# A change to a kernel

A Trainium2 kernel in raw Bass. Each change is traced through the code before it is run; then its result is given, and at the end why.

## The inputs

From the reference program:

~~~python
kernel_name = 'mk_sandwich_d1_jaxref_r8_ecb6a4'
~~~

The reference program's inputs, by name, type and shape:

~~~text
L0_attn_x: float32 [16, 256, 256]
L0_attn_in_proj_w: float32 [1288, 256]
L0_attn_conv_w: float32 [768, 4]
L0_attn_conv_b: float32 [768]
L0_attn_dt_bias: float32 [8]
L0_attn_A_log: float32 [8]
L0_attn_D: float32 [8]
L0_attn_norm_w: float32 [512]
L0_attn_out_proj_w: float32 [256, 512]
L0_ffn_gate_w: float32 [64, 256]
L0_ffn_w_gate: float32 [64, 176, 256]
L0_ffn_w_up: float32 [64, 176, 256]
L0_ffn_w_down: float32 [64, 256, 176]
L0_ffn_sh_gate: float32 [352, 256]
L0_ffn_sh_up: float32 [352, 256]
L0_ffn_sh_down: float32 [256, 352]
~~~

## The kernel

This version passes the check below. Parts that the changes do not touch are left out, as marked.

~~~python
from contextlib import ExitStack
import numpy as np
import concourse.bass as bass
from concourse import mybir
FP32 = mybir.dt.float32
BF16 = mybir.dt.bfloat16
I32 = mybir.dt.int32
U32 = mybir.dt.uint32
ALU = mybir.AluOpType
ACT = mybir.ActivationFunctionType
AX = mybir.AxisListType
P = 128
NB, SEQ, DM = 16, 256, 256
NT = NB * SEQ
TPB = SEQ // P
KD = DM // P
DI, DS, NH, HD, KW = 512, 128, 8, 64, 4
CD = DI + 2 * DS
CT = CD // P
XT = DI // P
CB, CC = XT, XT + 1
DIN = 2 * DI + 2 * DS + NH
NE, TOPK, FE, FS = 64, 6, 176, 352
CAP = 2 * ((NT * TOPK + NE - 1) // NE)
CAPT = CAP // P
MAIN = 3
WIDE = MAIN + 1
WR = WIDE * P
TAIL = CAPT - WIDE
F1 = FE - P
UO = 64
GW = 2 * P + UO + F1
FT = (FS + P - 1) // P
F2 = FS - (FT - 1) * P
NSLOT = NE * CAP
NQ = NE * CAPT // P
SKIP = 1 << 20
EPS = 1e-5
LOW = -1e30
PER = dict(
# ... lines 41 to 43 left out
                e_T_ps=KD, e_G_ps=3, e_tail=1, e_D_ps=2, s_U_ps=3, s_D_ps=1),
    scalar=dict(a_xT=1, a_conv0=CT, a_act=1, a_z=TPB, a_sp=3,
                b_edge=2, b_exp=TPB * NH, b_xs=TPB, b_st=1, d_ss=TPB, d_yT=TPB, c_hT=2, p_exp=2 * TPB,
                e_xTa=1, e_silu=2, e_eoa=1, s_silu=2),
    vector=dict(n_stats=5, n_norm=TPB, a_conv=(KW - 1) * CT, a_dtx=1, a_dt=2,
                b_small=4, b_xdt=3, b_m1=1, b_y=4, d_ms=1, d_ao=7, d_aon=TPB, d_h=5, d_hn=TPB,
                c_top=9, p_slot=17, e_xTv=1, e_hid=2, e_eov=1, s_hid=2, s_acc=20),
    gpsimd=dict(n_rstd=1, b_m0=1, b_skip=TPB, b_yg=TPB, d_rms=1, d_rs=1, d_x1=TPB, d_hrs=1,
                e_gidx=1, e_sidx=1, s_rs=1, s_out=TPB),
)
ROUND = {name: k for per in PER.values() for name, k in per.items()}
CREDIT = 2
def build(nc, T):
    ctx = ExitStack()
    with ctx:
        def sb(name, shape, dt=FP32, stack=ctx):
            return stack.enter_context(nc.sbuf_tensor(name, shape, dt))
        def sem(name):
            return ctx.enter_context(nc.semaphore(name))
        def pair(name):
            return [sem(name + "0"), sem(name + "1")]
        S = {name: sem(name) for name in ROUND}
        ld_x0, ld_x1, ld_w, ld_small, ld_c = (sem("ld_" + n) for n in "x0 x1 w small c".split())
        st_table, st_h, ld_table = sem("st_table"), pair("st_h"), sem("ld_table")
        sc_table, ld_gu, ld_dn, ga_x, sc_y, ld_y, st_out = (
            pair(n) for n in "sc_table ld_gu ld_dn ga_x sc_y ld_y st_out".split())
        const_pool, const_dve, const_act = sem("const_pool"), sem("const_dve"), sem("const_act")
        tick_sp, tick_pool, tick_dve = sem("tick_sp"), sem("tick_pool"), sem("tick_dve")
        cnt_ps, cnt_sb, tab_ps, tab_sb = sem("cnt_ps"), sem("cnt_sb"), sem("tab_ps"), sem("tab_sb")
        y_zero, y_ready = sem("y_zero"), sem("y_ready")
        ga_w, sc_w, w_idx = pair("ga_w"), pair("sc_w"), sem("w_idx")
# ... lines 75 to 77 left out
        hT_all = sb("hT_all", [P, KD, NT])
        w_all = sb("w_all", [P, NT // P * TOPK])
# ... lines 80 to 83 left out
        wsu = sb("wsu", [P, KD, 2 * FS])
        wsd = sb("wsd", [P, FT, DM])
# ... lines 86 to 90 left out
        pa = ExitStack()
        def sa(name, shape, dt=FP32):
            return sb(name, shape, dt, pa)
        tri = sa("tri", [P, P])
        tri_strict = sa("tri_strict", [P, P], BF16)
        ones16 = sa("ones16", [P, P], BF16)
        ident16 = sa("ident16", [P, P], BF16)
        mask4 = sa("mask4", [P, NH // 2 * P], BF16)
        cnt = sa("cnt", [P, NE])
        cnt16 = sa("cnt16", [P, NE], BF16)
        win = sa("win", [P, KD, DIN])
        wo = sa("wo", [P, XT, DM])
        wg = sa("wg", [P, KD, NE])
        convp = sa("convp", [P, CT, KW + 1])
        normw = sa("normw", [P, XT])
# ... lines 106 to 113 left out
        a_st, a_mv, a_ve, a_rs = sa("a_st", [P, TPB, 6]), sa("a_mv", [P, TPB, 2]), sa("a_ve", [P, TPB]), sa("a_rs", [P, TPB])
        xn = sa("xn", [P, TPB, DM])
        xT = sa("xT", [P, KD, SEQ])
        acc = sa("acc", [P, CT, SEQ])
        xbc = [sa(f"xbc{i}", [P, CT, SEQ]) for i in range(2)]
        zs = [sa(f"zs{i}", [P, TPB, DI]) for i in range(2)]
        dtx, dta, dte, dtl = (sa(n, [P, TPB, NH]) for n in "dtx dta dte dtl".split())
        dt = [sa(f"dt{i}", [P, TPB, NH]) for i in range(2)]
# ... lines 122 to 125 left out
        BT = sa("BT", [P, P])
        M = sa("M", [P, TPB, NH, P])
# ... lines 128 to 147 left out
        pb = ExitStack()
        def sbb(name, shape, dt=FP32):
            return sb(name, shape, dt, pb)
        tab = sbb("tab", [P, NQ, P, 2])
        xg = [sbb(f"xg{i}", [P, WIDE, DM]) for i in range(2)]
        xgT = [sbb(f"xgT{i}", [P, KD, WR]) for i in range(2)]
        g_idx = [sbb(f"g_idx{i}", [P, WIDE], I32) for i in range(2)]
# ... lines 155 to 159 left out
        t_xgT, t_sg, t_hd = (sbb(n, [P, 2, TAIL * P]) for n in "t_xgT t_sg t_hd".split())
        t_gi, t_si = sbb("t_gi", [P, TAIL], I32), sbb("t_si", [P, TAIL], I32)
        dummy = [sbb(f"dummy{i}", [P, 2]) for i in range(2)]
        s_sg, s_hd = sbb("s_sg", [P, FT, SEQ]), sbb("s_hd", [P, FT, SEQ])
        yb = [sbb(f"yb{i}", [P, TPB, TOPK, DM]) for i in range(2)]
        wb = sbb("wb", [P, TPB, TOPK])
        cacc, cn = sbb("cacc", [P, TPB, DM]), sbb("cn", [P, TPB, DM])
        c_st, c_mv, c_ve, c_rs = sbb("c_st", [P, TPB, 6]), sbb("c_mv", [P, TPB, 2]), sbb("c_ve", [P, TPB]), sbb("c_rs", [P, TPB])
        fin = [sbb(f"fin{i}", [P, TPB, DM]) for i in range(2)]
        pb.close()
        bank = [ctx.enter_context(nc.psum_tensor(f"bank{i}", [P, 512], FP32)) for i in range(8)]
        h_dram = nc.dram_tensor("h_rows", [NT, DM], FP32, kind="Internal").ap()
        table = nc.dram_tensor("slot_table", [NSLOT, 2], FP32, kind="Internal").ap()
        y_rows = nc.dram_tensor("y_rows", [NT * TOPK, DM], FP32, kind="Internal").ap()
        def start(eng, which):
            for name, k in PER[which].items():
                eng.sem_inc(S[name], CREDIT * k)
        def hold(eng):
            if eng is nc.gpsimd:
                eng.sem_inc(tick_pool, 1)
            elif eng is nc.sync:
                eng.sem_inc(tick_sp, 1)
        def hold_dve(i):
            if not isinstance(i, int):
                nc.vector.sem_inc(tick_dve, 1)
        def wait(eng, s, value):
            if isinstance(value, int) and value == 0:
                return
            eng.wait_ge(s, value)
            if not isinstance(value, int):
                hold(eng)
        def need(eng, name, i, n=None):
            if isinstance(i, int):
                if i < 0:
                    return
                if name[0] in "nabdcp":
                    i = min(i, NB - 1)
            k = ROUND[name]
            wait(eng, S[name], i * k + ((k if n is None else n) + CREDIT * k))
        def pipeline(eng, items, lags, work, peel=0):
            lo = max(lags) + max(lags) % 2 + peel
            hi = items + min(lags)
            hi -= (hi - lo) % 2
            def at(m, par, n=None):
                out = []
                for lag in lags:
                    q = par - lag
                    on = n is None or 0 <= n - lag < items
                    out.append((m * 2 + q, m + q // 2, q % 2) if on else None)
                return out
            for n in range(min(lags), lo):
                work(*at(n // 2, n % 2, n))
            with eng.Fori(lo // 2, hi // 2) as m:
                for par in range(2):
                    work(*at(m, par))
            for n in range(hi, items + max(lags)):
                work(*at(n // 2, n % 2, n))
        def count_of(eng, e):
            return eng.value_load(cnt_i[0:1, bass.ds(e, 1)])
        def counters(eng, *names):
            regs = [eng.alloc_register(n) for n in names]
            for reg in regs:
                eng.reg_mov(reg, 0)
            return regs
        def phase_a_over(eng):
            eng.wait_ge(cnt_sb, 3)
            for q in range(2):
                eng.wait_ge(sc_table[q], NB // 2 * TPB * TOPK * 16)
                eng.wait_ge(st_h[q], (NB // 2 + 1) * 16)
        block = ctx.enter_context(nc.Block())
        @block.sync
        def _(sp):
# ... lines 232 to 247 left out
            def load_gate_up(e, m, par):
                need(sp, "e_G_ps", e - 2)
                need(sp, "e_tail", e - 2)
                sp.dma_start(we[par][:, 0:KD * GW], T["we"][bass.ts(e, P), 0:KD * GW]).then_inc(ld_gu[par], 16)
            def load_down(e, m, par):
                need(sp, "e_D_ps", e - 2)
                need(sp, "e_tail", e - 2)
                sp.dma_start(we[par][:, KD * GW:], T["we"][bass.ts(e, P), KD * GW:]).then_inc(ld_dn[par], 16)
                sp.dma_start(we1[par][0:F1, :], T["we1"][bass.ts(e, F1), :]).then_inc(ld_dn[par], 16)
# ... lines 257 to 259 left out
            def store_h(b):
                if b:
                    need(sp, "d_hn", b[0])
                    sp.dma_start(h_dram[bass.ts(b[0], SEQ), :].rearrange("(t p) d -> p t d", p=P), h[:]
                                 ).then_inc(st_h[b[2]], 16)
# ... lines 265 to 280 left out
                    load_down(m * 2 + par - 1, m - 1 + par, 1 - par)
            load_down(NE - 1, NE // 2 - 1, 1)
            def load_y(b, m, par):
                need(sp, "s_acc", b - 2, 12)
                sp.dma_start(yb[par][:], y_rows[bass.ts(b, SEQ * TOPK), :].rearrange(
                    "(t p k) d -> p t k d", p=P, k=TOPK)).then_inc(ld_y[par], 16)
            def store_out(b, m, par):
                need(sp, "s_out", b)
                sp.dma_start(T["out"][bass.ts(b, SEQ), :].rearrange("(t p) d -> p t d", p=P), fin[par][:]
                             ).then_inc(st_out[par], 16)
# ... lines 291 to 306 left out
        def _(pool):
# ... lines 308 to 338 left out
            pool.iota(pay[1][:, :, 1].rearrange("p (t k) -> p t k", t=TPB),
                      pattern=[[P * TOPK, TPB], [1, TOPK]], base=-SEQ * TOPK, channel_multiplier=TOPK,
                      allow_small_or_imprecise_dtypes=True).then_inc(const_pool, 1)
            pool.wait_ge(const_dve, 3)
            pool.wait_ge(st_table, 16)
            def scatter_slots(f, part):
                for k in range(part * 3, part * 3 + 3):
                    pool.indirect_dma_start(
                        table, bass.IndirectOffsetOnAxis(ap=slot_i[f[2]][:, k:k + 1], axis=0),
                        pay[f[2]][:, k, :], None, bounds_check=NSLOT - 1, oob_is_err=False
                    ).then_inc(sc_table[f[2]], 16)
            def rows(n, b, d, f):
                if f:
                    need(pool, "p_slot", f[0])
                    scatter_slots(f, 0)
                if n:
                    need(pool, "n_stats", n[0])
                    need(pool, "n_norm", n[0] - 1)
                    pool.tensor_tensor(a_rs[:], a_ve[:], neghalf[:], ALU.pow).then_inc(S["n_rstd"], 1)
                if f:
                    scatter_slots(f, 1)
                if d:
                    need(pool, "d_ms", d[0])
                    pool.tensor_tensor(rms[:], ms[:], neghalf[:], ALU.pow).then_inc(S["d_rms"], 1)
                if b:
                    need(pool, "b_small", b[0])
                    need(pool, "b_exp", b[0], NH)
                    pool.tensor_tensor(M[:, 0], M[:, 0], Gm[:, 0:1, :].to_broadcast([P, NH, P]), ALU.mult
                                       ).then_inc(S["b_m0"], 1)
                if f:
                    scatter_slots(f, 2)
                if b:
                    need(pool, "b_y", b[0] - 1)
                    for t in range(TPB):
                        need(pool, "b_xs", b[0], t + 1)
                        pool.tensor_tensor(skip[:, t], xs[:, t], Dx[:].rearrange("p h d -> p (h d)"), ALU.mult
                                           ).then_inc(S["b_skip"], 1)
                if d:
                    need(pool, "d_ao", d[0])
                    pool.tensor_tensor(b_rst[:], b_ve[:], neghalf[:], ALU.pow).then_inc(S["d_rs"], 1)
                    for t in range(TPB):
                        need(pool, "d_aon", d[0], t + 1)
                        xrow = x_all[:, bass.ts(d[0] * TPB + t, DM)]
                        pool.tensor_tensor(xrow, xrow, aon[:, t], ALU.add).then_inc(S["d_x1"], 1)
                    need(pool, "d_h", d[0])
                    pool.tensor_tensor(h_rst[:], h_ve[:], neghalf[:], ALU.pow).then_inc(S["d_hrs"], 1)
                if f:
                    scatter_slots(f, 3)
                if b:
                    for t in range(TPB):
                        need(pool, "b_y", b[0], 1 if t == 0 else 4)
                        pool.tensor_tensor(yg[:, t], yg[:, t], zs[b[2]][:, t], ALU.mult).then_inc(S["b_yg"], 1)
# ... lines 391 to 401 left out
            def load(to, idx, j, done):
                pool.indirect_dma_start(to[:, j, :], None, h_dram,
                                        bass.IndirectOffsetOnAxis(ap=idx[:, j:j + 1], axis=0),
                                        bounds_check=NT - 1, oob_is_err=False).then_inc(done, 16)
            def gather(e, m, par):
                need(pool, "e_T_ps", e - 2)
                pool.tensor_copy(g_idx[par][:], tok_idx[:, bass.ds(e * CAPT, WIDE)]).then_inc(S["e_gidx"], 1)
                need(pool, "e_gidx", e)
                for j in range(MAIN):
                    load(xg[par], g_idx[par], j, ga_x[par])
                n = count_of(pool, e)
                with pool.If(n > MAIN * P):
                    load(xg[par], g_idx[par], MAIN, ga_w[par])
                pool.sem_inc(tick_pool, 1)
            def gather_tail(e):
                n = count_of(pool, e)
                with pool.If(n > WR):
                    r = pool.snap(n_ga)
                    wait(pool, t_T_ps, r + 1)
                    pool.tensor_copy(t_gi[:], tok_idx[:, bass.ds(e * CAPT + WIDE, TAIL)]).then_inc(t_idx, 1)
                    wait(pool, t_idx, r + pool.snap(n_sc) + 1)
                    for j in range(TAIL):
                        load(t_xg, t_gi, j, t_ga)
                    pool.reg_add(n_ga, n_ga, 1)
                pool.sem_inc(tick_pool, 1)
# ... lines 427 to 429 left out
                pool.tensor_copy(s_idx[par][:], row_idx[:, bass.ds(e * CAPT, WIDE)]).then_inc(S["e_sidx"], 1)
                need(pool, "e_sidx", e)
                def store(src, idx, j, done):
                    pool.indirect_dma_start(y_rows, bass.IndirectOffsetOnAxis(ap=idx[:, j:j + 1], axis=0),
                                            src[:, j, :], None, bounds_check=NT * TOPK - 1, oob_is_err=False
                                            ).then_inc(done, 16)
# ... lines 436 to 451 left out
            def expert_rows(g, t, d):
                if d:
                    scatter(*d)
                if g:
                    gather(*g)
                if t:
                    gather_tail(t[0])
            pipeline(pool, NE, [0, 2, 5], expert_rows, peel=2)
            pool.sem_inc(const_pool, 1)
            def finish(b):
                if b:
                    need(pool, "s_acc", b[0], 18)
                    pool.tensor_tensor(c_rs[:], c_ve[:], neghalf[:], ALU.pow).then_inc(S["s_rs"], 1)
                    wait(pool, st_out[b[2]], (b[1] + 1) * 16)
                    for t in range(TPB):
                        need(pool, "s_acc", b[0], 19 + t)
                        pool.tensor_tensor(fin[b[2]][:, t], cn[:, t], x_all[:, bass.ts(b[0] * TPB + t, DM)],
                                           ALU.add).then_inc(S["s_out"], 1)
            pipeline(pool, NB, [1], finish)
        @block.tensor
        def _(pe):
            start(pe, "tensor")
            def mm(out, lhsT, rhs, first=True, last=True):
                return nc.tensor.matmul(out, lhsT, rhs, start=first, stop=last)
            def rotate(out, in_):
                return nc.tensor.transpose(out, in_, ident[:])
            pe.wait_ge(const_pool, 4)
            pe.wait_ge(ld_w, 16)
            pe.wait_ge(ld_small, 80)
            pe.wait_ge(const_dve, 2 + XT)
            def transposed(out, src):
                for k in range(KD):
                    for t in range(TPB):
                        last = rotate(out[:, k * SEQ + t * P:k * SEQ + (t + 1) * P], src[:, t, bass.ts(k, P)])
                return last
            def cumulate(b, t, banks):
                for half in range(2):
                    out = bank[banks[half]]
                    mm(out[:], ident16[:], mask4[:], True, False)
                    for hh in range(NH // 2):
                        at = half * (NH // 2) + hh
                        last = mm(out[:, bass.ts(hh, P)], dA[b[2]][:, t, at:at + 1].to_broadcast([P, P]), tri[:],
                                  False, hh == NH // 2 - 1)
                last.then_inc(S["b_cum_ps"], 1)
            def project(a, k0, out):
                for k in range(k0, k0 + 2):
                    for dd in range(KD):
                        last = mm(out[:, bass.ts(k % 2, SEQ)], win[:, dd, DI + k * P:DI + (k + 1) * P],
                                  xT[:, dd, :], dd == 0, dd == KD - 1)
                last.then_inc(S["a_xbc_ps"], 1)
            def within(b, t, out):
                for hh in range(NH):
                    last = mm(out[:, bass.ts(hh, HD)], M[:, t, hh, :], xdt[:, t, bass.ts(hh, HD)])
                last.then_inc(S["b_yd_ps"], 1)
            def mamba(a, b, d, c, p):
# ... lines 507 to 510 left out
                if b:
                    B = xbc[b[2]]
# ... lines 513 to 597 left out
                if b:
                    need(pe, "b_xdt", b[0])
                    need(pe, "b_small", b[0])
                    need(pe, "a_conv", b[0] + 1, 6)
                    mm(bank[6][:], BT[:], xw[:]).then_inc(S["b_st_ps"], 1)
                    need(pe, "b_m0", b[0])
                    need(pe, "a_conv", b[0] + 1, 12)
                    within(b, 0, bank[5])
                    need(pe, "b_st", b[0])
                    need(pe, "a_conv", b[0] + 1)
                    mm(bank[7][:], B[:, CC, P:2 * P], state[:]).then_inc(S["b_yo_ps"], 1)
                    need(pe, "b_m1", b[0])
                    within(b, 1, bank[6])
            pipeline(pe, NB, [1, 2, 3, 4, 5], mamba)
            need(pe, "p_slot", NB - 1)
            mm(bank[0][:, 0:NE], ones16[:], cnt16[:]).then_inc(cnt_ps, 1)
            phase_a_over(pe)
            pe.wait_ge(ld_table, 16)
            for q in range(NQ):
                for f in range(2):
# ... lines 618 to 621 left out
            n_ga, n_tail = counters(pe, "pe_wide0", "pe_wide1"), counters(pe, "pe_tails")[0]
            def gate_up(par, xT_, at, n, done):
                for k, (col, m) in enumerate(((0, P), (P, P), (2 * P, UO + F1))):
                    for dd in range(KD):
                        last = mm(bank[2 + k][0:m, at:at + n], we[par][:, dd * GW + col:dd * GW + col + m],
                                  xT_[:, dd, at:at + n], dd == 0, dd == KD - 1)
                    if done is not None:
                        last.then_inc(done, 1)
            def down(par, out, hd, j):
                mm(out, hd[:, 0, bass.ts(j, P)], we[par][:, KD * GW:], True, False)
                return mm(out, hd[:, 1, bass.ts(j, P)], we1[par][:], False, True)
# ... lines 633 to 693 left out
            need(pe, "e_eoa", NE - 1)
            need(pe, "e_eov", NE - 1)
            need(pe, "e_hid", NE - 1)
            pe.wait_ge(ld_c, 32)
            def shared(u, d):
                if u:
                    o = 3 * u[2]
                    need(pe, "s_hid", u[0] - 2)
                    cols = bass.ts(u[0], SEQ)
                    for k, parts in enumerate((((0, P), (P, P)), ((FS, P), (FS + P, P)),
                                               ((2 * P, F2), (FS + 2 * P, F2)))):
                        for i, (at, n) in enumerate(parts):
                            for dd in range(KD):
                                last = mm(bank[o + k][0:n, bass.ts(i, SEQ)], wsu[:, dd, at:at + n],
                                          hT_all[:, dd, cols], dd == 0, dd == KD - 1)
                        last.then_inc(S["s_U_ps"], 1)
                if d:
                    need(pe, "s_hid", d[0])
                    need(pe, "s_acc", d[0] - 2, 3)
                    for t in range(TPB):
                        for f in range(FT):
                            n = P if f < FT - 1 else F2
                            last = mm(bank[6 + d[2]][:, bass.ts(t, DM)], s_hd[0:n, f, bass.ts(t, P)],
                                      wsd[0:n, f, :], f == 0, f == FT - 1)
                    last.then_inc(S["s_D_ps"], 1)
            pipeline(pe, NB, [0, 1], shared)
        @block.scalar
        def _(act):
            start(act, "scalar")
# ... lines 723 to 726 left out
            def decays(b, t, banks):
                need(act, "b_cum_ps", b[0], t + 1)
                for hh in range(NH):
                    f(M[:, t, hh, :], bank[banks[hh // 4]][:, bass.ts(hh % 4, P)], ACT.Exp,
                      bias=ncum[:, t, hh:hh + 1]).then_inc(S["b_exp"], 1)
            def last_tap(a, k0, out):
                need(act, "a_xbc_ps", a[0], k0 // 2 + 1)
                for k in range(k0, k0 + 2):
                    f(acc[:, k, :], out[:, bass.ts(k % 2, SEQ)], ACT.Identity,
                      bias=convp[:, k, KW:KW + 1], scale=convp[:, k, KW - 1:KW]).then_inc(S["a_conv0"], 1)
            def mamba(a, b, d, c, p):
# ... lines 738 to 791 left out
                if a:
# ... lines 793 to 801 left out
                    for t in range(TPB):
                        need(act, "a_z_ps", a[0], t + 1)
                        f(zs[a[2]][:, t], bank[2 + t][:], ACT.Silu).then_inc(S["a_z"], 1)
                if b:
                    need(act, "b_st_ps", b[0])
                    need(act, "b_yo_ps", b[0] - 1)
                    f(state[:], bank[6][:], ACT.Copy).then_inc(S["b_st"], 1)
                if a:
                    need(act, "a_conv", a[0])
                    need(act, "b_yo_ps", a[0] - 2)
                    f(xbc[a[2]][:], acc[:], ACT.Silu).then_inc(S["a_act"], 1)
            pipeline(act, NB, [1, 2, 3, 4, 5], mamba)
            phase_a_over(act)
            n_tail, = counters(act, "act_tails")
            act.sem_inc(t_eo, 1)
            def expert(t, g, d):
                if t:
                    need(act, "e_T_ps", t[0], 1)
                    need(act, "e_G_ps", t[0] - 2)
                    f(xgT[t[2]][:, 0, :], bank[0][:], ACT.Copy).then_inc(S["e_xTa"], 1)
                if g:
                    n = count_of(act, g[0])
# ... lines 824 to 837 left out
                if g:
                    with act.If(n > WR):
                        act.wait_ge(t_G_ps, r * 3 + 3)
                        f(t_sg[:, 0, :], bank[2][:, 0:TAIL * P], ACT.Silu).then_inc(t_silu, 1)
                        f(t_sg[0:F1, 1, :], bank[4][0:F1, 0:TAIL * P], ACT.Silu).then_inc(t_silu, 1)
                        act.wait_ge(t_D_ps, r + 1)
                        act.wait_ge(t_free, r + 1)
                        f(t_out[:].rearrange("p j d -> p (j d)"), bank[7][:], ACT.Copy).then_inc(t_eo, 1)
                        act.reg_add(n_tail, n_tail, 1)
                    act.nop()
            pipeline(act, NE, [2, 3, 4], expert, peel=2)
            def shared(u):
                if u:
                    o = 3 * u[2]
                    need(act, "s_hid", u[0] - 1)
                    need(act, "s_U_ps", u[0], 1)
                    f(s_sg[:, 0:2, :].rearrange("p k s -> p (k s)"), bank[o][:], ACT.Silu).then_inc(S["s_silu"], 1)
                    need(act, "s_U_ps", u[0])
                    f(s_sg[0:F2, 2, :], bank[o + 2][0:F2, 0:SEQ], ACT.Silu).then_inc(S["s_silu"], 1)
            pipeline(act, NB, [0], shared)
        @block.vector
        def _(dve):
            start(dve, "vector")
# ... lines 861 to 863 left out
            dve.wait_ge(const_act, 1)
            v.tensor_scalar(negA[:], expA[:], -1.0, None, ALU.mult).then_inc(const_dve, 1)
            v.tensor_copy(Dx[:], hpar[:, 2, :][:, :, None].to_broadcast([P, NH, HD])).then_inc(const_dve, 1)
            for k in range(XT):
                v.tensor_scalar(wo[:, k, :], wo[:, k, :], normw[:, k:k + 1], None, ALU.mult).then_inc(const_dve, 1)
            v.memset(cnt[:], 0.0).then_inc(const_dve, 1)
            v.memset(cnt16[:], 0.0).then_inc(const_dve, 1)
            dve.wait_ge(const_dve, 4 + XT)
            dve.wait_ge(ld_x0, 16)
            def moments(name, n, src, st, mv, ve):
                item, base = name
                hold_dve(base)
                for t in range(TPB):
                    v.bn_stats(out=st[:, t, :], in_=src(t)).then_inc(S[item], 1)
                need(dve, item, base, n + 2)
                hold_dve(base)
                for t in range(TPB):
                    v.bn_aggr(out=mv[:, t, :], in_=st[:, t, :]).then_inc(S[item], 1)
                need(dve, item, base, n + 4)
                v.tensor_scalar(ve[:], mv[:, :, 1], EPS, None, ALU.add).then_inc(S[item], 1)
            def bc(ap, n):
                shape = list(ap.shape) + [n]
                return ap[(slice(None),) * len(ap.shape) + (None,)].to_broadcast(shape)
            def heads(ap):
                return ap.rearrange("p (h d) -> p h d", h=NH)
            def taps(a, k0, out):
                need(dve, "a_conv0", a[0], k0 + 2)
                for s in range(1, KW):
                    for k in range(k0, k0 + 2):
                        if s > 1:
                            need(dve, "a_conv", a[0], k0 * (KW - 1) + (s - 2) * 2 + k % 2 + 1)
                        v.scalar_tensor_tensor(
                            out=acc[:, k, s:], in0=out[:, k % 2 * SEQ:(k % 2 + 1) * SEQ - s],
                            scalar=convp[:, k, KW - 1 - s:KW - s], in1=acc[:, k, s:],
                            op0=ALU.mult, op1=ALU.add).then_inc(S["a_conv"], 1)
# ... lines 899 to 977 left out
                    v.tensor_copy(lg[:].rearrange("p t e -> p (t e)"), bank[4][:, P:P + TPB * NE]).then_inc(S["c_top"], 1)
# ... lines 979 to 993 left out
                    v.tensor_scalar(nmx[:], mx[:, :, 0], -1.0, None, ALU.mult).then_inc(S["c_top"], 1)
                    need(dve, "c_top", c[0], 5)
                    v.tensor_copy(ixf[:], ix[:, :, 0:TOPK]).then_inc(S["c_top"], 1)
# ... lines 997 to 1029 left out
                def nth(i):
                    need(dve, "p_slot", p[0], i)
                def done(ins):
                    ins.then_inc(S["p_slot"], 1)
# ... lines 1034 to 1067 left out
            dve.wait_ge(cnt_ps, 1)
            v.tensor_copy(cnt_i[:, 0:NE], bank[0][:, 0:NE]).then_inc(cnt_sb, 1)
            v.tensor_reduce(out=cnt[:, 0:1], in_=bank[0][:, 0:NE], axis=AX.X, op=ALU.max).then_inc(cnt_sb, 1)
            dve.wait_ge(cnt_sb, 2)
            v.tensor_copy(cnt_i[:, NE:NE + 1], cnt[:, 0:1]).then_inc(cnt_sb, 1)
            phase_a_over(dve)
            dve.wait_ge(tab_ps, 2 * NQ)
            for q in range(NQ):
                v.tensor_copy(tok_idx[:, bass.ts(q, P)], bank[0][:, bass.ts(q, P)]).then_inc(tab_sb, 1)
# ... lines 1077 to 1079 left out
            def expert(t, g, d):
                if t:
                    need(dve, "e_T_ps", t[0])
                    need(dve, "e_G_ps", t[0] - 2)
                    v.tensor_copy(xgT[t[2]][:, 1, :], bank[1][:]).then_inc(S["e_xTv"], 1)
                if g:
                    need(dve, "e_D_ps", g[0] - 2)
# ... lines 1087 to 1102 left out
                    v.tensor_copy(eo[d[2]][:, 2, :], bank[6][:, 0:DM]).then_inc(S["e_eov"], 1)
# ... lines 1104 to 1116 left out
                dve.wait_ge(sc_w[i], dve.snap(n_w[i]) * 16 + 16)
                dve.sem_inc(tick_dve, 1)
            dve.sem_inc(w_idx, 1)
            def shared(u, d):
                if u:
                    o = 3 * u[2]
                    need(dve, "s_D_ps", u[0] - 1)
                    need(dve, "s_U_ps", u[0])
                    need(dve, "s_silu", u[0])
                    v.tensor_tensor(s_hd[:, 0:2, :].rearrange("p k s -> p (k s)"),
                                    s_sg[:, 0:2, :].rearrange("p k s -> p (k s)"), bank[o + 1][:], ALU.mult
                                    ).then_inc(S["s_hid"], 1)
                    v.tensor_tensor(s_hd[0:F2, 2, :], s_sg[0:F2, 2, :], bank[o + 2][0:F2, SEQ:2 * SEQ], ALU.mult
                                    ).then_inc(S["s_hid"], 1)
                if d:
                    def nth(n):
                        need(dve, "s_acc", d[0], n)
                    def done(ins):
                        ins.then_inc(S["s_acc"], 1)
                    need(dve, "s_acc", d[0] - 1)
                    done(v.tensor_copy(wb[:].rearrange("p t k -> p (t k)"),
                                       w_all[:, bass.ts(d[0], TPB * TOPK)]))
                    nth(1)
                    wait(dve, ld_y[d[2]], (d[1] + 1) * 16)
                    need(dve, "s_D_ps", d[0])
                    for k in range(TOPK):
                        for t in range(TPB):
                            if k:
                                nth(2 * k + t)
                            prev = cacc[:, t] if k else bank[6 + d[2]][:, bass.ts(t, DM)]
                            done(v.scalar_tensor_tensor(out=cacc[:, t], in0=yb[d[2]][:, t, k, :],
                                                        scalar=wb[:, t, k:k + 1], in1=prev,
                                                        op0=ALU.mult, op1=ALU.add))
                    nth(13)
                    moments(("s_acc", d[0]), 13, lambda t: cacc[:, t], c_st, c_mv, c_ve)
                    need(dve, "s_rs", d[0])
                    need(dve, "s_out", d[0] - 1)
                    for t in range(TPB):
                        done(v.tensor_scalar(cn[:, t], cacc[:, t], c_mv[:, t, 0:1], c_rs[:, t:t + 1],
                                             ALU.subtract, ALU.mult))
            pipeline(dve, NB, [0, 1], shared)
def kernel(**inputs):
    import concourse.bacc as bacc
    from concourse.bass_utils import run_bass_kernel_spmd
    g = {n.removeprefix("L0_"): np.asarray(a) for n, a in inputs.items()}
    def on_partitions(a):
        return np.ascontiguousarray(a.reshape(-1, P, a.shape[-1]).transpose(1, 0, 2))
    gate_t, up_t, down_t = (g[n].transpose(0, 2, 1) for n in ("ffn_w_gate", "ffn_w_up", "ffn_w_down"))
    gu = np.zeros((NE, DM, GW), np.float32)
    gu[:, :, 0:P], gu[:, :, P:2 * P] = gate_t[:, :, 0:P], up_t[:, :, 0:P]
    gu[:, :, 2 * P:2 * P + F1], gu[:, :, 2 * P + UO:] = gate_t[:, :, P:], up_t[:, :, P:]
    gu = gu.reshape(NE, KD, P, GW).transpose(0, 2, 1, 3).reshape(NE, P, KD * GW)
    sd = np.zeros((FT * P, DM), np.float32)
    sd[:FS] = g["ffn_sh_down"].T
    arrays = dict(
        x=np.ascontiguousarray(g["attn_x"].reshape(NT, DM)),
        win=on_partitions(g["attn_in_proj_w"].T),
        wo=on_partitions(g["attn_out_proj_w"].T),
        convp=on_partitions(np.concatenate([g["attn_conv_w"], g["attn_conv_b"][:, None]], axis=1)),
        normw=np.ascontiguousarray(g["attn_norm_w"].reshape(XT, P).T),
        hpar=np.stack([g["attn_dt_bias"], g["attn_A_log"], g["attn_D"]]),
        wg=on_partitions(g["ffn_gate_w"].T),
        wsu=on_partitions(np.concatenate([g["ffn_sh_gate"].T, g["ffn_sh_up"].T], axis=1)),
        wsd=on_partitions(sd),
        we=np.ascontiguousarray(np.concatenate([gu, down_t[:, 0:P, :]], axis=2).reshape(NE * P, -1)),
        we1=np.ascontiguousarray(down_t[:, P:, :].reshape(NE * F1, DM)),
    )
    nc = bacc.Bacc("TRN2", target_bir_lowering=False, num_devices=1)
    T = {n: nc.dram_tensor("in_" + n, a.shape, mybir.dt.from_np(a.dtype), kind="ExternalInput").ap()
         for n, a in arrays.items()}
    T["out"] = nc.dram_tensor("out", (NT, DM), FP32, kind="ExternalOutput").ap()
    build(nc, T)
    r = run_bass_kernel_spmd(nc, [{"in_" + n: a for n, a in arrays.items()}], core_ids=[0])
    return r.results[0]["out"].reshape(NB, SEQ, DM)
~~~

## The check

Each version is built for the chip and then run in the instruction-level simulator with its race detector on. The run must end, and the outputs must be finite and agree with the reference within bounds. A version can fail by a data race, a semaphore race, a deadlock, NaN or inf, wrong values, a read of memory that it has not written, or a refusal by the build. The simulator fills memory that was never written with NaN and refuses most reads of bytes that still belong to an earlier tile.

## Change 1, to the kernel above

~~~diff
--- before.py
+++ after.py
@@ -33,6 +33,8 @@
 FT = (FS + P - 1) // P
 F2 = FS - (FT - 1) * P
 NSLOT = NE * CAP
+EARLY = 8
+OWN = 3
 NQ = NE * CAPT // P
 SKIP = 1 << 20
 EPS = 1e-5
@@ -44,12 +46,13 @@
                 e_T_ps=KD, e_G_ps=3, e_tail=1, e_D_ps=2, s_U_ps=3, s_D_ps=1),
     scalar=dict(a_xT=1, a_conv0=CT, a_act=1, a_z=TPB, a_sp=3,
                 b_edge=2, b_exp=TPB * NH, b_xs=TPB, b_st=1, d_ss=TPB, d_yT=TPB, c_hT=2, p_exp=2 * TPB,
-                e_xTa=1, e_silu=2, e_eoa=1, s_silu=2),
+                e_xTa=1, e_silu=2, e_eoa=1, s_silu=2, s_keep=1,
+                y_wa=1, y_mul=TPB * (TOPK - OWN)),
     vector=dict(n_stats=5, n_norm=TPB, a_conv=(KW - 1) * CT, a_dtx=1, a_dt=2,
                 b_small=4, b_xdt=3, b_m1=1, b_y=4, d_ms=1, d_ao=7, d_aon=TPB, d_h=5, d_hn=TPB,
-                c_top=9, p_slot=17, e_xTv=1, e_hid=2, e_eov=1, s_hid=2, s_acc=20),
+                c_top=9, p_slot=17, e_xTv=1, e_hid=2, e_eov=1, s_hid=2, s_acc=15),
     gpsimd=dict(n_rstd=1, b_m0=1, b_skip=TPB, b_yg=TPB, d_rms=1, d_rs=1, d_x1=TPB, d_hrs=1,
-                e_gidx=1, e_sidx=1, s_rs=1, s_out=TPB),
+                e_gidx=1, e_sidx=1, y_sum=2, s_rs=1, s_out=TPB),
 )
 ROUND = {name: k for per in PER.values() for name, k in per.items()}
 CREDIT = 2
@@ -68,7 +71,7 @@
         sc_table, ld_gu, ld_dn, ga_x, sc_y, ld_y, st_out = (
             pair(n) for n in "sc_table ld_gu ld_dn ga_x sc_y ld_y st_out".split())
         const_pool, const_dve, const_act = sem("const_pool"), sem("const_dve"), sem("const_act")
-        tick_sp, tick_pool, tick_dve = sem("tick_sp"), sem("tick_pool"), sem("tick_dve")
+        tick_sp, tick_pool, tick_dve, tick_act = (sem("tick_" + n) for n in "sp pool dve act".split())
         cnt_ps, cnt_sb, tab_ps, tab_sb = sem("cnt_ps"), sem("cnt_sb"), sem("tab_ps"), sem("tab_sb")
         y_zero, y_ready = sem("y_zero"), sem("y_ready")
         ga_w, sc_w, w_idx = pair("ga_w"), pair("sc_w"), sem("w_idx")
@@ -91,6 +94,10 @@
         pa = ExitStack()
         def sa(name, shape, dt=FP32):
             return sb(name, shape, dt, pa)
+        win = sa("win", [P, KD, DIN])
+        wo = sa("wo", [P, XT, DM])
+        acc = sa("acc", [P, CT, SEQ])
+        xbc = [sa(f"xbc{i}", [P, CT, SEQ]) for i in range(2)]
         tri = sa("tri", [P, P])
         tri_strict = sa("tri_strict", [P, P], BF16)
         ones16 = sa("ones16", [P, P], BF16)
@@ -98,8 +105,6 @@
         mask4 = sa("mask4", [P, NH // 2 * P], BF16)
         cnt = sa("cnt", [P, NE])
         cnt16 = sa("cnt16", [P, NE], BF16)
-        win = sa("win", [P, KD, DIN])
-        wo = sa("wo", [P, XT, DM])
         wg = sa("wg", [P, KD, NE])
         convp = sa("convp", [P, CT, KW + 1])
         normw = sa("normw", [P, XT])
@@ -114,8 +119,6 @@
         a_st, a_mv, a_ve, a_rs = sa("a_st", [P, TPB, 6]), sa("a_mv", [P, TPB, 2]), sa("a_ve", [P, TPB]), sa("a_rs", [P, TPB])
         xn = sa("xn", [P, TPB, DM])
         xT = sa("xT", [P, KD, SEQ])
-        acc = sa("acc", [P, CT, SEQ])
-        xbc = [sa(f"xbc{i}", [P, CT, SEQ]) for i in range(2)]
         zs = [sa(f"zs{i}", [P, TPB, DI]) for i in range(2)]
         dtx, dta, dte, dtl = (sa(n, [P, TPB, NH]) for n in "dtx dta dte dtl".split())
         dt = [sa(f"dt{i}", [P, TPB, NH]) for i in range(2)]
@@ -148,6 +151,8 @@
         pb = ExitStack()
         def sbb(name, shape, dt=FP32):
             return sb(name, shape, dt, pb)
+        s_sg, s_hd = sbb("s_sg", [P, FT, SEQ]), sbb("s_hd", [P, FT, SEQ])
+        kept = sbb("kept", [P, EARLY * TPB * DM])
         tab = sbb("tab", [P, NQ, P, 2])
         xg = [sbb(f"xg{i}", [P, WIDE, DM]) for i in range(2)]
         xgT = [sbb(f"xgT{i}", [P, KD, WR]) for i in range(2)]
@@ -160,9 +165,9 @@
         t_xgT, t_sg, t_hd = (sbb(n, [P, 2, TAIL * P]) for n in "t_xgT t_sg t_hd".split())
         t_gi, t_si = sbb("t_gi", [P, TAIL], I32), sbb("t_si", [P, TAIL], I32)
         dummy = [sbb(f"dummy{i}", [P, 2]) for i in range(2)]
-        s_sg, s_hd = sbb("s_sg", [P, FT, SEQ]), sbb("s_hd", [P, FT, SEQ])
         yb = [sbb(f"yb{i}", [P, TPB, TOPK, DM]) for i in range(2)]
-        wb = sbb("wb", [P, TPB, TOPK])
+        wb, wa = sbb("wb", [P, TPB, TOPK]), sbb("wa", [P, TPB, TOPK])
+        rest = [sbb(f"rest{i}", [P, TPB, DM]) for i in range(2)]
         cacc, cn = sbb("cacc", [P, TPB, DM]), sbb("cn", [P, TPB, DM])
         c_st, c_mv, c_ve, c_rs = sbb("c_st", [P, TPB, 6]), sbb("c_mv", [P, TPB, 2]), sbb("c_ve", [P, TPB]), sbb("c_rs", [P, TPB])
         fin = [sbb(f"fin{i}", [P, TPB, DM]) for i in range(2)]
@@ -196,7 +201,7 @@
                     i = min(i, NB - 1)
             k = ROUND[name]
             wait(eng, S[name], i * k + ((k if n is None else n) + CREDIT * k))
-        def pipeline(eng, items, lags, work, peel=0):
+        def pipeline(eng, items, lags, work, peel=0, first=0):
             lo = max(lags) + max(lags) % 2 + peel
             hi = items + min(lags)
             hi -= (hi - lo) % 2
@@ -205,7 +210,7 @@
                 for lag in lags:
                     q = par - lag
                     on = n is None or 0 <= n - lag < items
-                    out.append((m * 2 + q, m + q // 2, q % 2) if on else None)
+                    out.append((m * 2 + (q + first), m + (q + first) // 2, q % 2) if on else None)
                 return out
             for n in range(min(lags), lo):
                 work(*at(n // 2, n % 2, n))
@@ -281,7 +286,8 @@
                     load_down(m * 2 + par - 1, m - 1 + par, 1 - par)
             load_down(NE - 1, NE // 2 - 1, 1)
             def load_y(b, m, par):
-                need(sp, "s_acc", b - 2, 12)
+                need(sp, "s_acc", b - 2, 7)
+                need(sp, "y_sum", b - 2)
                 sp.dma_start(yb[par][:], y_rows[bass.ts(b, SEQ * TOPK), :].rearrange(
                     "(t p k) d -> p t k d", p=P, k=TOPK)).then_inc(ld_y[par], 16)
             def store_out(b, m, par):
@@ -340,7 +346,6 @@
                       pattern=[[P * TOPK, TPB], [1, TOPK]], base=-SEQ * TOPK, channel_multiplier=TOPK,
                       allow_small_or_imprecise_dtypes=True).then_inc(const_pool, 1)
             pool.wait_ge(const_dve, 3)
-            pool.wait_ge(st_table, 16)
             def scatter_slots(f, part):
                 for k in range(part * 3, part * 3 + 3):
                     pool.indirect_dma_start(
@@ -349,6 +354,8 @@
                     ).then_inc(sc_table[f[2]], 16)
             def rows(n, b, d, f):
                 if f:
+                    if isinstance(f[0], int) and f[0] == 0:
+                        pool.wait_ge(st_table, 16)
                     need(pool, "p_slot", f[0])
                     scatter_slots(f, 0)
                 if n:
@@ -458,16 +465,23 @@
                     gather_tail(t[0])
             pipeline(pool, NE, [0, 2, 5], expert_rows, peel=2)
             pool.sem_inc(const_pool, 1)
-            def finish(b):
-                if b:
-                    need(pool, "s_acc", b[0], 18)
+            def finish(c, b):
+                if c:
+                    need(pool, "y_mul", c[0])
+                    need(pool, "s_acc", c[0] - 2, 8)
+                    y, out = yb[c[2]], rest[c[2]][:]
+                    pool.tensor_tensor(out, y[:, :, OWN, :], y[:, :, OWN + 1, :], ALU.add).then_inc(S["y_sum"], 1)
+                    need(pool, "y_sum", c[0], 1)
+                    pool.tensor_tensor(out, out, y[:, :, OWN + 2, :], ALU.add).then_inc(S["y_sum"], 1)
+                if b:
+                    need(pool, "s_acc", b[0], 13)
                     pool.tensor_tensor(c_rs[:], c_ve[:], neghalf[:], ALU.pow).then_inc(S["s_rs"], 1)
                     wait(pool, st_out[b[2]], (b[1] + 1) * 16)
                     for t in range(TPB):
-                        need(pool, "s_acc", b[0], 19 + t)
+                        need(pool, "s_acc", b[0], 14 + t)
                         pool.tensor_tensor(fin[b[2]][:, t], cn[:, t], x_all[:, bass.ts(b[0] * TPB + t, DM)],
                                            ALU.add).then_inc(S["s_out"], 1)
-            pipeline(pool, NB, [1], finish)
+            pipeline(pool, NB, [0, 1], finish)
         @block.tensor
         def _(pe):
             start(pe, "tensor")
@@ -611,6 +625,34 @@
             pipeline(pe, NB, [1, 2, 3, 4, 5], mamba)
             need(pe, "p_slot", NB - 1)
             mm(bank[0][:, 0:NE], ones16[:], cnt16[:]).then_inc(cnt_ps, 1)
+            need(pe, "d_x1", NB - 1)
+            need(pe, "c_hT", NB - 1)
+            pe.wait_ge(cnt_sb, 3)
+            pe.wait_ge(ld_c, 32)
+            def shared(u, d, late=False):
+                if u:
+                    o = 3 * u[2]
+                    need(pe, "s_hid", u[0] - 2)
+                    cols = bass.ts(u[0], SEQ)
+                    for k, parts in enumerate((((0, P), (P, P)), ((FS, P), (FS + P, P)),
+                                               ((2 * P, F2), (FS + 2 * P, F2)))):
+                        for i, (at, n) in enumerate(parts):
+                            for dd in range(KD):
+                                last = mm(bank[o + k][0:n, bass.ts(i, SEQ)], wsu[:, dd, at:at + n],
+                                          hT_all[:, dd, cols], dd == 0, dd == KD - 1)
+                        last.then_inc(S["s_U_ps"], 1)
+                if d:
+                    need(pe, "s_hid", d[0])
+                    need(pe, "s_acc" if late else "s_keep", d[0] - 2, 3 if late else 1)
+                    for t in range(TPB):
+                        for f in range(FT):
+                            n = P if f < FT - 1 else F2
+                            last = mm(bank[6 + d[2]][:, bass.ts(t, DM)], s_hd[0:n, f, bass.ts(t, P)],
+                                      wsd[0:n, f, :], f == 0, f == FT - 1)
+                    last.then_inc(S["s_D_ps"], 1)
+            pipeline(pe, EARLY, [0, 1], shared)
+            need(pe, "s_hid", EARLY - 1)
+            need(pe, "s_keep", EARLY - 1)
             phase_a_over(pe)
             pe.wait_ge(ld_table, 16)
             for q in range(NQ):
@@ -694,29 +736,7 @@
             need(pe, "e_eoa", NE - 1)
             need(pe, "e_eov", NE - 1)
             need(pe, "e_hid", NE - 1)
-            pe.wait_ge(ld_c, 32)
-            def shared(u, d):
-                if u:
-                    o = 3 * u[2]
-                    need(pe, "s_hid", u[0] - 2)
-                    cols = bass.ts(u[0], SEQ)
-                    for k, parts in enumerate((((0, P), (P, P)), ((FS, P), (FS + P, P)),
-                                               ((2 * P, F2), (FS + 2 * P, F2)))):
-                        for i, (at, n) in enumerate(parts):
-                            for dd in range(KD):
-                                last = mm(bank[o + k][0:n, bass.ts(i, SEQ)], wsu[:, dd, at:at + n],
-                                          hT_all[:, dd, cols], dd == 0, dd == KD - 1)
-                        last.then_inc(S["s_U_ps"], 1)
-                if d:
-                    need(pe, "s_hid", d[0])
-                    need(pe, "s_acc", d[0] - 2, 3)
-                    for t in range(TPB):
-                        for f in range(FT):
-                            n = P if f < FT - 1 else F2
-                            last = mm(bank[6 + d[2]][:, bass.ts(t, DM)], s_hd[0:n, f, bass.ts(t, P)],
-                                      wsd[0:n, f, :], f == 0, f == FT - 1)
-                    last.then_inc(S["s_D_ps"], 1)
-            pipeline(pe, NB, [0, 1], shared)
+            pipeline(pe, NB - EARLY, [0, 1], lambda u, d: shared(u, d, True), first=EARLY)
         @block.scalar
         def _(act):
             start(act, "scalar")
@@ -811,6 +831,18 @@
                     need(act, "b_yo_ps", a[0] - 2)
                     f(xbc[a[2]][:], acc[:], ACT.Silu).then_inc(S["a_act"], 1)
             pipeline(act, NB, [1, 2, 3, 4, 5], mamba)
+            def shared(u, d):
+                if u:
+                    o = 3 * u[2]
+                    need(act, "s_hid", u[0] - 1)
+                    need(act, "s_U_ps", u[0], 1)
+                    f(s_sg[:, 0:2, :].rearrange("p k s -> p (k s)"), bank[o][:], ACT.Silu).then_inc(S["s_silu"], 1)
+                    need(act, "s_U_ps", u[0])
+                    f(s_sg[0:F2, 2, :], bank[o + 2][0:F2, 0:SEQ], ACT.Silu).then_inc(S["s_silu"], 1)
+                if d:
+                    need(act, "s_D_ps", d[0])
+                    f(kept[:, bass.ts(d[0], TPB * DM)], bank[6 + d[2]][:], ACT.Copy).then_inc(S["s_keep"], 1)
+            pipeline(act, EARLY, [0, 1], shared)
             phase_a_over(act)
             n_tail, = counters(act, "act_tails")
             act.sem_inc(t_eo, 1)
@@ -846,15 +878,25 @@
                         act.reg_add(n_tail, n_tail, 1)
                     act.nop()
             pipeline(act, NE, [2, 3, 4], expert, peel=2)
-            def shared(u):
+            def weigh(b):
+                need(act, "s_acc", b[0] - 1, 1)
+                need(act, "y_mul", b[0] - 1)
+                act.sem_inc(tick_act, 1)
+                f(wa[:].rearrange("p t k -> p (t k)"), w_all[:, bass.ts(b[0], TPB * TOPK)], ACT.Copy
+                  ).then_inc(S["y_wa"], 1)
+                need(act, "y_wa", b[0])
+                wait(act, ld_y[b[2]], (b[1] + 1) * 16)
+                for k in range(OWN, TOPK):
+                    for t in range(TPB):
+                        f(yb[b[2]][:, t, k, :], yb[b[2]][:, t, k, :], ACT.Copy, scale=wa[:, t, k:k + 1]
+                          ).then_inc(S["y_mul"], 1)
+            def last_phase(b, u):
+                if b:
+                    weigh(b)
                 if u:
-                    o = 3 * u[2]
-                    need(act, "s_hid", u[0] - 1)
-                    need(act, "s_U_ps", u[0], 1)
-                    f(s_sg[:, 0:2, :].rearrange("p k s -> p (k s)"), bank[o][:], ACT.Silu).then_inc(S["s_silu"], 1)
-                    need(act, "s_U_ps", u[0])
-                    f(s_sg[0:F2, 2, :], bank[o + 2][0:F2, 0:SEQ], ACT.Silu).then_inc(S["s_silu"], 1)
-            pipeline(act, NB, [0], shared)
+                    shared(u, None)
+            pipeline(act, EARLY, [0], weigh)
+            pipeline(act, NB - EARLY, [0, 0], last_phase, first=EARLY)
         @block.vector
         def _(dve):
             start(dve, "vector")
@@ -1070,6 +1112,17 @@
             v.tensor_reduce(out=cnt[:, 0:1], in_=bank[0][:, 0:NE], axis=AX.X, op=ALU.max).then_inc(cnt_sb, 1)
             dve.wait_ge(cnt_sb, 2)
             v.tensor_copy(cnt_i[:, NE:NE + 1], cnt[:, 0:1]).then_inc(cnt_sb, 1)
+            def shared(u):
+                o = 3 * u[2]
+                need(dve, "s_D_ps", u[0] - 1)
+                need(dve, "s_U_ps", u[0])
+                need(dve, "s_silu", u[0])
+                v.tensor_tensor(s_hd[:, 0:2, :].rearrange("p k s -> p (k s)"),
+                                s_sg[:, 0:2, :].rearrange("p k s -> p (k s)"), bank[o + 1][:], ALU.mult
+                                ).then_inc(S["s_hid"], 1)
+                v.tensor_tensor(s_hd[0:F2, 2, :], s_sg[0:F2, 2, :], bank[o + 2][0:F2, SEQ:2 * SEQ], ALU.mult
+                                ).then_inc(S["s_hid"], 1)
+            pipeline(dve, EARLY, [0], shared)
             phase_a_over(dve)
             dve.wait_ge(tab_ps, 2 * NQ)
             for q in range(NQ):
@@ -1117,44 +1170,46 @@
                 dve.wait_ge(sc_w[i], dve.snap(n_w[i]) * 16 + 16)
                 dve.sem_inc(tick_dve, 1)
             dve.sem_inc(w_idx, 1)
-            def shared(u, d):
+            def combine(d, late=False):
+                def nth(n):
+                    need(dve, "s_acc", d[0], n)
+                def done(ins):
+                    ins.then_inc(S["s_acc"], 1)
+                need(dve, "s_acc", d[0] - 1)
+                done(v.tensor_copy(wb[:].rearrange("p t k -> p (t k)"), w_all[:, bass.ts(d[0], TPB * TOPK)]))
+                nth(1)
+                wait(dve, ld_y[d[2]], (d[1] + 1) * 16)
+                if late:
+                    need(dve, "s_D_ps", d[0])
+                for k in range(OWN):
+                    for t in range(TPB):
+                        if k:
+                            nth(2 * k + t)
+                            prev = cacc[:, t]
+                        elif late:
+                            prev = bank[6 + d[2]][:, bass.ts(t, DM)]
+                        else:
+                            prev = kept[:, bass.ts(d[0] * TPB + t, DM)]
+                        done(v.scalar_tensor_tensor(out=cacc[:, t], in0=yb[d[2]][:, t, k, :],
+                                                    scalar=wb[:, t, k:k + 1], in1=prev,
+                                                    op0=ALU.mult, op1=ALU.add))
+                need(dve, "y_sum", d[0])
+                nth(7)
+                done(v.tensor_tensor(cacc[:], cacc[:], rest[d[2]][:], ALU.add))
+                nth(8)
+                moments(("s_acc", d[0]), 8, lambda t: cacc[:, t], c_st, c_mv, c_ve)
+                need(dve, "s_rs", d[0])
+                need(dve, "s_out", d[0] - 1)
+                for t in range(TPB):
+                    done(v.tensor_scalar(cn[:, t], cacc[:, t], c_mv[:, t, 0:1], c_rs[:, t:t + 1],
+                                         ALU.subtract, ALU.mult))
+            def last_phase(u, d):
                 if u:
-                    o = 3 * u[2]
-                    need(dve, "s_D_ps", u[0] - 1)
-                    need(dve, "s_U_ps", u[0])
-                    need(dve, "s_silu", u[0])
-                    v.tensor_tensor(s_hd[:, 0:2, :].rearrange("p k s -> p (k s)"),
-                                    s_sg[:, 0:2, :].rearrange("p k s -> p (k s)"), bank[o + 1][:], ALU.mult
-                                    ).then_inc(S["s_hid"], 1)
-                    v.tensor_tensor(s_hd[0:F2, 2, :], s_sg[0:F2, 2, :], bank[o + 2][0:F2, SEQ:2 * SEQ], ALU.mult
-                                    ).then_inc(S["s_hid"], 1)
-                if d:
-                    def nth(n):
-                        need(dve, "s_acc", d[0], n)
-                    def done(ins):
-                        ins.then_inc(S["s_acc"], 1)
-                    need(dve, "s_acc", d[0] - 1)
-                    done(v.tensor_copy(wb[:].rearrange("p t k -> p (t k)"),
-                                       w_all[:, bass.ts(d[0], TPB * TOPK)]))
-                    nth(1)
-                    wait(dve, ld_y[d[2]], (d[1] + 1) * 16)
-                    need(dve, "s_D_ps", d[0])
-                    for k in range(TOPK):
-                        for t in range(TPB):
-                            if k:
-                                nth(2 * k + t)
-                            prev = cacc[:, t] if k else bank[6 + d[2]][:, bass.ts(t, DM)]
-                            done(v.scalar_tensor_tensor(out=cacc[:, t], in0=yb[d[2]][:, t, k, :],
-                                                        scalar=wb[:, t, k:k + 1], in1=prev,
-                                                        op0=ALU.mult, op1=ALU.add))
-                    nth(13)
-                    moments(("s_acc", d[0]), 13, lambda t: cacc[:, t], c_st, c_mv, c_ve)
-                    need(dve, "s_rs", d[0])
-                    need(dve, "s_out", d[0] - 1)
-                    for t in range(TPB):
-                        done(v.tensor_scalar(cn[:, t], cacc[:, t], c_mv[:, t, 0:1], c_rs[:, t:t + 1],
-                                             ALU.subtract, ALU.mult))
-            pipeline(dve, NB, [0, 1], shared)
+                    shared(u)
+                if d:
+                    combine(d, True)
+            pipeline(dve, EARLY, [0], combine)
+            pipeline(dve, NB - EARLY, [0, 1], last_phase, first=EARLY)
 def kernel(**inputs):
     import concourse.bacc as bacc
     from concourse.bass_utils import run_bass_kernel_spmd
~~~

### Trace

1. The hunks, in order.
 - Constants: `EARLY = 8`, `OWN = 3`.
 - `PER`: scalar gains `s_keep=1`, `y_wa=1`, `y_mul=TPB * (TOPK - OWN)` = 6. `s_acc` goes from 20 to 15. Pool gains `y_sum=2`.
 - A semaphore `tick_act` is added.
 - `win`, `wo`, `acc`, `xbc` move to the front of the `pa` stack.
 - `s_sg`, `s_hd` and new `kept` move to the front of the `pb` stack; `wa` and `rest` are added.
 - `pipeline` gains `first`, added to item numbers.
 - sync: `load_y` waits on `s_acc` count 7 and on `y_sum`.
 - pool: the `st_table` wait moves into `rows`; `finish` gains a stage `c` that sums `yb` columns 3 to 5 into `rest`.
 - tensor: `shared` runs for items 0 to 7 before `phase_a_over`, and for 8 to 15 after the experts.
 - scalar: early `shared` plus a copy to `kept`; `weigh` scales `yb` in place; `last_phase` runs `weigh` then `shared`.
 - vector: early `shared`; `combine` for 0 to 7 from `kept`; `last_phase` runs `shared` then `combine` for 8 to 15.

2. Do the early buffers land on live phase A data? Bytes per partition: `win` is 2·1288·4 = 10304, `wo` 4096, `acc` 6144, each `xbc` 6144. So `xbc0` spans 20544 to 26688. On the other stack `s_sg` and `s_hd` take 3072 each and `kept` takes 8·2·256·4 = 16384, ending at 22528. The overlap is with `win`, `wo`, `acc` and the head of `xbc0`. ACT writes `s_sg` only after `need(act, "s_U_ps", u[0], 1)`. Those matmuls follow `need(pe, "d_x1", NB - 1)`, `need(pe, "c_hT", NB - 1)` and `pe.wait_ge(cnt_sb, 3)`. The PE reads of `win` and `wo` come earlier on a queue whose matmuls complete in program order, as the Trainium skill's TensorE page states. The final uses of `acc` and `xbc0` feed the chain that ends in `c_hT`. `h` and the scatter payloads lie outside the overlapped bytes. No collision shows.

3. PSUM banks in the early run: `o = 3 * u[2]` gives banks 0 to 5, and `d` uses 6 or 7. Bank 0 held the counts. Its DVE readers raise `cnt_sb`, and PE waits for 3. Before the experts, PE waits for `s_hid` and `s_keep` of item 7, which cover the last readers of all eight banks. `ld_c` is now waited for before the experts; the lines that issue it are left out, so no conclusion rests on it.

4. The moved `st_table` wait: `f[0]` is an int in the prologue, and item 0 falls there because `lo` is at least the largest lag. If so, the first scatter stays behind the wait. Which buffer feeds the table fill is left out.

5. `pipeline` with `first=8`, lags [0, 1], 8 items: `lo` = 2, `hi` = 8. At n=0, `u` = (8, 4, 0) and `d` is None. At n=1, `u` = (9, 4, 1) and `d` = (8, 4, 0). At lag 1 with par 0, q = -1 gives item 2m+7 and half m+3, parity 1, which is consistent. The last trip, n=8, has `d` = 15.

6. Counts in `combine`: 1 copy, 6 multiply-adds, 1 add, 2 stats, 2 aggregates, 1 epsilon, 2 normalise, so 15. Pool's 13 and 14+t agree, and `load_y`'s 7 covers DVE's last read of `yb`. `y_mul` is 2·3 = 6 and `y_sum` is 2. With credit, `need(act, "s_acc", b[0] - 1, 1)` at b=0 asks for -15+1+30 = 16, below the 30 given at start, so it passes.

7. `yb` sharing: ACT rewrites columns k of 3 and up, DVE reads 0 to 2, and Pool reads 3 to 5 after `need(pool, "y_mul", c[0])`. The reload waits for `need(sp, "y_sum", b - 2)` as well. `rest` is rewritten only after `s_acc` c-2 count 8, DVE's read of it. `wa` is rewritten after `y_mul` b-1. These accesses are ordered.

8. Does the early combine run? DVE does combine 0 to 7; ACT does weigh 0 to 7. Weigh 5 needs the first increment of combine 4, which DVE reaches once combine 3 is complete. Combine 3 needs `s_rs` 3 from Pool's step with c=4, b=3, which needs `y_mul` 4, behind the first increment of combine 3 only. So the early half advances, given that sync issues each load before the store that follows; those sync lines are left out.

9. Is there a cycle between ACT and DVE in the late half? ACT runs `pipeline(act, NB - EARLY, [0, 0], last_phase, first=EARLY)`: `weigh(b)` first, then `shared(u, None)`, with the same item. DVE runs lags [0, 1]: `shared(u)` first, then `combine(d, True)`, one item behind.
 - Item 8: weigh(8) needs `s_acc` of 7 at count 1: 7·15+1+30 = 136, met inside early combine 7. ACT then gives `s_silu` 8, and DVE does shared(8).
 - Item 9 on ACT: weigh(9) runs `need(act, "s_acc", b[0] - 1, 1)`, that is 8·15+1+30 = 151. After combine 7, `s_acc` holds 30+8·15 = 150. The 151st increment is the `wb` copy of combine(8).
 - Item 9 on DVE: n=1 calls shared(9) before combine(8). shared(9) runs `need(dve, "s_silu", u[0])`, which needs both Silu increments of item 9.
 - Those two are issued by ACT's shared(9), placed after weigh(9) in ACT's one instruction stream.
 ACT waits for DVE's combine(8); DVE waits in shared(9) for ACT.

10. Could anything break that cycle? `need` clamps only names beginning with one of "nabdcp", so index 8 is used as it stands. The credit is already in the 150. Only `combine` increments `s_acc`, and only `shared` on ACT increments `s_silu`. The waits stand on in-order queues: the Trainium skill gives ScalarE and VectorE strict FIFO. Each `last_phase` call order is fixed by its body, so the cycle is met on every schedule.

11. Space: the growth is `kept` 16384, `rest` 4096 and `wa` 48; the total cannot be formed from the printed lines. Operands are legal: Pool touches only SBUF, and ACT reads PSUM for `kept`.

12. Weighing: no certain race or stale read shows before the late half. The wait for `s_acc` at 151 against 150, closed into a ring by `s_silu` of item 9, is certain. The forecast is a run that finishes the experts and the first eight combines, then stops with ACT in weigh(9) and DVE in shared(9).

Verdict before the run: it deadlocks (chance of passing: 4 in 100).

### Result

The version deadlocked.

~~~text
DeadlockException: Deadlock detected!
simulate(): machine quiescent with 8 timeline(s) still parked — deadlock:
  Core 0: DVE waits for ACT, ACT waits for DVE.
  The program has branches, so an instruction said to be still to come may never run.
  Core 0: DVE is stuck at I-8520 (TensorTensor, kernel.py:1120): s_silu (Sem137) is 22 and must be >= 24. ACT I-5821 (Activation, kernel.py:839) adds 1 on each pass of its loop, and ACT is stuck in that loop at I-9013; 3 more instructions would add to it.
  Core 0: ACT is stuck at I-9013 (FusedRegOps, just before kernel.py:885): s_acc (Sem161) is 150 and must be >= 151. DVE I-8523 (TensorCopy, kernel.py:1179) would add 1, but comes 2 instructions after I-8520, where DVE is stuck; 59 more instructions would add to it.
  Core 0: PE is stuck at I-8950 (FusedRegOps, just before kernel.py:489): s_hid (Sem160) is 22 and must be >= 24. DVE I-8520 (TensorTensor, kernel.py:1120) would add 1, but DVE is stuck at it; 5 more instructions would add to it.
  Core 0: SP is stuck at I-259 (EventSemaphore, just before kernel.py:295): s_out (Sem174) is 20 and must be >= 22. PL I-2278 (TensorTensor, kernel.py:482) adds 1 on each pass of its loop, and PL is stuck in that loop at I-2307; 5 more instructions would add to it.
  Core 0: PL is stuck at I-2307 (EventSemaphore, just before kernel.py:473): y_mul (Sem140) is 66 and must be >= 72. ACT I-5805 (Activation, kernel.py:891) adds 1 on each pass of its loop, and ACT is stuck in that loop a
~~~

## Trying a fix

Step 9 found this. ACT's stop at `s_acc` 150 against 151 is weigh(9); DVE's stop at `s_silu` 22 against 24 is shared(9), before combine(8). `last_phase` on ACT must issue `shared` before `weigh`, so that DVE can reach combine(8).

~~~diff
--- before.py
+++ after.py
@@ -892,8 +892,8 @@
                           ).then_inc(S["y_mul"], 1)
             def last_phase(b, u):
-                if b:
-                    weigh(b)
                 if u:
                     shared(u, None)
+                if b:
+                    weigh(b)
             pipeline(act, EARLY, [0], weigh)
             pipeline(act, NB - EARLY, [0, 0], last_phase, first=EARLY)
~~~

ACT's shared(9) needs only `s_hid` 8 and `s_U_ps` 9, so DVE passes shared(9) and the `wb` copy of combine(8) raises `s_acc` to 151. weigh(9) then frees Pool's step and `s_rs` 8. No count, buffer or wait changes. The remaining risk is a race or wrong values in late combines that never ran, and the left-out order of sync's loads and stores. Chance of passing: 88 in 100.

The patched version passed the check.

The pass confirms the swap: ACT's Silus of item 9 no longer stand behind `weigh`, and all late combines finish with agreeing values. It does not vouch for a chip, where the patched version was not run. The patch cures the fault and keeps every stage of the change. Only `weigh` of item 8 could have run ahead of its item's `s_U_ps` before the swap; for items 9 to 15, `weigh` waits for the `wb` copy of the item before, and DVE issues that copy only after `shared` of the same item, which needs that item's Silus. No other printed place needs mending.

## Why change 1 failed

A wait deadlocks when the increment it asks for comes, in another engine's stream, after a wait on work placed behind the first wait. The rule comes from the code, with the Trainium skill's strict FIFO for ScalarE and VectorE: a chip would hang too. The earlier kernel had DVE's same order, but ACT had no `weigh` and never waited on `s_acc`.

The trace in hindsight. Step 9 decided it, and step 10 closed the escapes. Step 4's reason does not carry: "falls there because `lo` is at least the largest lag" fails for an even largest lag with no `peel`, since `range(min(lags), lo)` stops before `lo` and item 0 of that lag would then run inside `Fori`. Pool's lags for `rows` are left out, so that step rested on unseen lines. Step 8's condition on sync's order also rested on left-out lines; the failing run settles the early half, since `s_acc` reached 150, and the patched version's pass settles the late half. The trace named no second fault, and none showed once the ring was open.

To carry over. When a change adds a stage to one engine's loop that waits on another engine's later stage, write both engines' call orders for all the items that the lags put side by side, and check that no wait stands ahead of the work the other engine needs to reach its increment.
